# Layer-1 partial sums of the CIN tile moved from SBUF into finished PSUM banks, with the bank release points adjusted

A Trainium2 kernel in raw Bass, reviewed for correctness before it was run.

## The reference

~~~python
import numpy as np
import jax
import jax.numpy as jnp
def _softmax(x, axis=-1):
    return jax.nn.softmax(x, axis=axis)
def _gelu(x):
    return jax.nn.gelu(x, approximate=True)
def _silu(x):
    return jax.nn.silu(x)
def _sigmoid(x):
    return jax.nn.sigmoid(x)
def _layernorm(x, axis=-1, eps=1e-05):
    m = jnp.mean(x, axis=axis, keepdims=True)
    v = jnp.var(x, axis=axis, keepdims=True)
    return (x - m) / jnp.sqrt(v + eps)
def _scatter_add(tgt, idx, src, axis=0):
    return tgt.at[idx].add(src)
def _segment_sum(src, seg, n):
    return jax.ops.segment_sum(src, seg, n)
kernel_name = 'mk_dlrm_tower_d1_rec_r8_8ad175'
def setup_inputs(seed: int=0):
    np.random.seed(seed)
    _w = jnp.asarray
    def _rec_inputs():
        import jax
        import jax.numpy as jnp
        _tk = jax.random.key(seed)
        dense_ctx = jax.random.normal(jax.random.fold_in(_tk, 190), (1024, 16), jnp.float32)
        ids = jnp.stack([jax.random.randint(jax.random.fold_in(_tk, 200 + f), (1024,), 0, v, jnp.int32) for f, v in enumerate([12500, 125000, 125000, 1250, 1250, 1250, 1250, 1250, 12500, 125000, 12500, 12500, 1250, 1000, 1250, 12500, 12500, 125000, 125000, 125000, 1000, 1000, 125000, 1250, 125000, 1000, 12500, 125000, 125000, 125000, 125000, 1250, 1250, 1250, 1000, 1250, 1250, 125000, 125000])], axis=1)
        tbl_0 = 0.05 * jax.random.normal(jax.random.fold_in(_tk, 500 + 0), (12500, 16), jnp.float32)
        tbl_1 = 0.05 * jax.random.normal(jax.random.fold_in(_tk, 500 + 1), (125000, 16), jnp.float32)
        tbl_2 = 0.05 * jax.random.normal(jax.random.fold_in(_tk, 500 + 2), (125000, 16), jnp.float32)
        tbl_3 = 0.05 * jax.random.normal(jax.random.fold_in(_tk, 500 + 3), (1250, 16), jnp.float32)
        tbl_4 = 0.05 * jax.random.normal(jax.random.fold_in(_tk, 500 + 4), (1250, 16), jnp.float32)
        tbl_5 = 0.05 * jax.random.normal(jax.random.fold_in(_tk, 500 + 5), (1250, 16), jnp.float32)
        tbl_6 = 0.05 * jax.random.normal(jax.random.fold_in(_tk, 500 + 6), (1250, 16), jnp.float32)
        tbl_7 = 0.05 * jax.random.normal(jax.random.fold_in(_tk, 500 + 7), (1250, 16), jnp.float32)
        tbl_8 = 0.05 * jax.random.normal(jax.random.fold_in(_tk, 500 + 8), (12500, 16), jnp.float32)
        tbl_9 = 0.05 * jax.random.normal(jax.random.fold_in(_tk, 500 + 9), (125000, 16), jnp.float32)
        tbl_10 = 0.05 * jax.random.normal(jax.random.fold_in(_tk, 500 + 10), (12500, 16), jnp.float32)
        tbl_11 = 0.05 * jax.random.normal(jax.random.fold_in(_tk, 500 + 11), (12500, 16), jnp.float32)
        tbl_12 = 0.05 * jax.random.normal(jax.random.fold_in(_tk, 500 + 12), (1250, 16), jnp.float32)
        tbl_13 = 0.05 * jax.random.normal(jax.random.fold_in(_tk, 500 + 13), (1000, 16), jnp.float32)
        tbl_14 = 0.05 * jax.random.normal(jax.random.fold_in(_tk, 500 + 14), (1250, 16), jnp.float32)
        tbl_15 = 0.05 * jax.random.normal(jax.random.fold_in(_tk, 500 + 15), (12500, 16), jnp.float32)
        tbl_16 = 0.05 * jax.random.normal(jax.random.fold_in(_tk, 500 + 16), (12500, 16), jnp.float32)
        tbl_17 = 0.05 * jax.random.normal(jax.random.fold_in(_tk, 500 + 17), (125000, 16), jnp.float32)
        tbl_18 = 0.05 * jax.random.normal(jax.random.fold_in(_tk, 500 + 18), (125000, 16), jnp.float32)
        tbl_19 = 0.05 * jax.random.normal(jax.random.fold_in(_tk, 500 + 19), (125000, 16), jnp.float32)
        tbl_20 = 0.05 * jax.random.normal(jax.random.fold_in(_tk, 500 + 20), (1000, 16), jnp.float32)
        tbl_21 = 0.05 * jax.random.normal(jax.random.fold_in(_tk, 500 + 21), (1000, 16), jnp.float32)
        tbl_22 = 0.05 * jax.random.normal(jax.random.fold_in(_tk, 500 + 22), (125000, 16), jnp.float32)
        tbl_23 = 0.05 * jax.random.normal(jax.random.fold_in(_tk, 500 + 23), (1250, 16), jnp.float32)
        tbl_24 = 0.05 * jax.random.normal(jax.random.fold_in(_tk, 500 + 24), (125000, 16), jnp.float32)
        tbl_25 = 0.05 * jax.random.normal(jax.random.fold_in(_tk, 500 + 25), (1000, 16), jnp.float32)
        tbl_26 = 0.05 * jax.random.normal(jax.random.fold_in(_tk, 500 + 26), (12500, 16), jnp.float32)
        tbl_27 = 0.05 * jax.random.normal(jax.random.fold_in(_tk, 500 + 27), (125000, 16), jnp.float32)
        tbl_28 = 0.05 * jax.random.normal(jax.random.fold_in(_tk, 500 + 28), (125000, 16), jnp.float32)
        tbl_29 = 0.05 * jax.random.normal(jax.random.fold_in(_tk, 500 + 29), (125000, 16), jnp.float32)
        tbl_30 = 0.05 * jax.random.normal(jax.random.fold_in(_tk, 500 + 30), (125000, 16), jnp.float32)
        tbl_31 = 0.05 * jax.random.normal(jax.random.fold_in(_tk, 500 + 31), (1250, 16), jnp.float32)
        tbl_32 = 0.05 * jax.random.normal(jax.random.fold_in(_tk, 500 + 32), (1250, 16), jnp.float32)
        tbl_33 = 0.05 * jax.random.normal(jax.random.fold_in(_tk, 500 + 33), (1250, 16), jnp.float32)
        tbl_34 = 0.05 * jax.random.normal(jax.random.fold_in(_tk, 500 + 34), (1000, 16), jnp.float32)
        tbl_35 = 0.05 * jax.random.normal(jax.random.fold_in(_tk, 500 + 35), (1250, 16), jnp.float32)
        tbl_36 = 0.05 * jax.random.normal(jax.random.fold_in(_tk, 500 + 36), (1250, 16), jnp.float32)
        tbl_37 = 0.05 * jax.random.normal(jax.random.fold_in(_tk, 500 + 37), (125000, 16), jnp.float32)
        tbl_38 = 0.05 * jax.random.normal(jax.random.fold_in(_tk, 500 + 38), (125000, 16), jnp.float32)
        _rk = jax.random.fold_in(_tk, 7)
        W_top1 = 0.05 * jax.random.normal(jax.random.fold_in(_tk, 801), (400, 512), jnp.float32)
        W_top2 = 0.0441942 * jax.random.normal(jax.random.fold_in(_tk, 802), (512, 256), jnp.float32)
        W_top3 = 0.0625 * jax.random.normal(jax.random.fold_in(_tk, 803), (256, 1), jnp.float32)
        b_top1 = jnp.zeros((512,), jnp.float32)
        b_top2 = jnp.zeros((256,), jnp.float32)
        return (dense_ctx, ids, tbl_0, tbl_1, tbl_2, tbl_3, tbl_4, tbl_5, tbl_6, tbl_7, tbl_8, tbl_9, tbl_10, tbl_11, tbl_12, tbl_13, tbl_14, tbl_15, tbl_16, tbl_17, tbl_18, tbl_19, tbl_20, tbl_21, tbl_22, tbl_23, tbl_24, tbl_25, tbl_26, tbl_27, tbl_28, tbl_29, tbl_30, tbl_31, tbl_32, tbl_33, tbl_34, tbl_35, tbl_36, tbl_37, tbl_38, W_top1, b_top1, W_top2, b_top2, W_top3)
    dense_ctx, ids, tbl_0, tbl_1, tbl_2, tbl_3, tbl_4, tbl_5, tbl_6, tbl_7, tbl_8, tbl_9, tbl_10, tbl_11, tbl_12, tbl_13, tbl_14, tbl_15, tbl_16, tbl_17, tbl_18, tbl_19, tbl_20, tbl_21, tbl_22, tbl_23, tbl_24, tbl_25, tbl_26, tbl_27, tbl_28, tbl_29, tbl_30, tbl_31, tbl_32, tbl_33, tbl_34, tbl_35, tbl_36, tbl_37, tbl_38, W_top1, b_top1, W_top2, b_top2, W_top3 = _rec_inputs()
    def _L0_rec_setup():
        import jax, jax.numpy as jnp
        import numpy as np
        B, F0, D = (256, 39, 16)
        CROSS = [128, 128, 128]
        key = jax.random.key(seed)
        k0, k1, k2, k3 = jax.random.split(key, 4)
        inputs = jax.random.normal(k0, (B, F0, D), dtype=jnp.float32)
        f0 = jax.random.normal(k1, (F0 * F0, CROSS[0]), dtype=jnp.float32) * 0.05
        f1 = jax.random.normal(k2, (CROSS[0] * F0, CROSS[1]), dtype=jnp.float32) * 0.05
        f2 = jax.random.normal(k3, (CROSS[1] * F0, CROSS[2]), dtype=jnp.float32) * 0.05
        return {'inputs': inputs, 'f0': f0, 'f1': f1, 'f2': f2}
    _L0_rec_all = _L0_rec_setup()
    _L0_rec_in = {k: v for k, v in _L0_rec_all.items() if k in ('f0', 'f1', 'f2')}
    del _L0_rec_all
    return {'dense_ctx': dense_ctx, 'ids': ids, 'tbl_0': tbl_0, 'tbl_1': tbl_1, 'tbl_2': tbl_2, 'tbl_3': tbl_3, 'tbl_4': tbl_4, 'tbl_5': tbl_5, 'tbl_6': tbl_6, 'tbl_7': tbl_7, 'tbl_8': tbl_8, 'tbl_9': tbl_9, 'tbl_10': tbl_10, 'tbl_11': tbl_11, 'tbl_12': tbl_12, 'tbl_13': tbl_13, 'tbl_14': tbl_14, 'tbl_15': tbl_15, 'tbl_16': tbl_16, 'tbl_17': tbl_17, 'tbl_18': tbl_18, 'tbl_19': tbl_19, 'tbl_20': tbl_20, 'tbl_21': tbl_21, 'tbl_22': tbl_22, 'tbl_23': tbl_23, 'tbl_24': tbl_24, 'tbl_25': tbl_25, 'tbl_26': tbl_26, 'tbl_27': tbl_27, 'tbl_28': tbl_28, 'tbl_29': tbl_29, 'tbl_30': tbl_30, 'tbl_31': tbl_31, 'tbl_32': tbl_32, 'tbl_33': tbl_33, 'tbl_34': tbl_34, 'tbl_35': tbl_35, 'tbl_36': tbl_36, 'tbl_37': tbl_37, 'tbl_38': tbl_38, 'W_top1': W_top1, 'b_top1': b_top1, 'W_top2': W_top2, 'b_top2': b_top2, 'W_top3': W_top3, 'L0_rec_f0': _L0_rec_in['f0'], 'L0_rec_f1': _L0_rec_in['f1'], 'L0_rec_f2': _L0_rec_in['f2']}
def reference(dense_ctx, ids, tbl_0, tbl_1, tbl_2, tbl_3, tbl_4, tbl_5, tbl_6, tbl_7, tbl_8, tbl_9, tbl_10, tbl_11, tbl_12, tbl_13, tbl_14, tbl_15, tbl_16, tbl_17, tbl_18, tbl_19, tbl_20, tbl_21, tbl_22, tbl_23, tbl_24, tbl_25, tbl_26, tbl_27, tbl_28, tbl_29, tbl_30, tbl_31, tbl_32, tbl_33, tbl_34, tbl_35, tbl_36, tbl_37, tbl_38, W_top1, b_top1, W_top2, b_top2, W_top3, L0_rec_f0, L0_rec_f1, L0_rec_f2):
    import jax
    import jax.numpy as jnp
    def _L0_rec_ref(inputs, f0, f1, f2):
        import jax, jax.numpy as jnp
        import numpy as np
        B, F0, D = (256, 39, 16)
        CROSS = [128, 128, 128]
        filters = [f0, f1, f2]
        x0 = inputs
        xk = inputs
        outs = []
        for W in filters:
            b, f, d = x0.shape
            g = xk.shape[1]
            z = jnp.einsum('bfd,bgd->bfgd', x0, xk).reshape(b, f * g, d)
            cur = jnp.einsum('bpd,pm->bmd', z, W)
            outs.append(cur)
            xk = cur
        result = jnp.concatenate(outs, axis=1)
        return jnp.sum(result, axis=-1)
    e = jnp.stack([tbl_0[ids[:, 0]], tbl_1[ids[:, 1]], tbl_2[ids[:, 2]], tbl_3[ids[:, 3]], tbl_4[ids[:, 4]], tbl_5[ids[:, 5]], tbl_6[ids[:, 6]], tbl_7[ids[:, 7]], tbl_8[ids[:, 8]], tbl_9[ids[:, 9]], tbl_10[ids[:, 10]], tbl_11[ids[:, 11]], tbl_12[ids[:, 12]], tbl_13[ids[:, 13]], tbl_14[ids[:, 14]], tbl_15[ids[:, 15]], tbl_16[ids[:, 16]], tbl_17[ids[:, 17]], tbl_18[ids[:, 18]], tbl_19[ids[:, 19]], tbl_20[ids[:, 20]], tbl_21[ids[:, 21]], tbl_22[ids[:, 22]], tbl_23[ids[:, 23]], tbl_24[ids[:, 24]], tbl_25[ids[:, 25]], tbl_26[ids[:, 26]], tbl_27[ids[:, 27]], tbl_28[ids[:, 28]], tbl_29[ids[:, 29]], tbl_30[ids[:, 30]], tbl_31[ids[:, 31]], tbl_32[ids[:, 32]], tbl_33[ids[:, 33]], tbl_34[ids[:, 34]], tbl_35[ids[:, 35]], tbl_36[ids[:, 36]], tbl_37[ids[:, 37]], tbl_38[ids[:, 38]]], axis=1)
    z = _L0_rec_ref(e, L0_rec_f0, L0_rec_f1, L0_rec_f2)
    z = z.reshape(z.shape[0], -1)
    h = jnp.concatenate([z, dense_ctx], axis=1)
    h = jnp.maximum(h @ W_top1 + b_top1, 0.0)
    h = jnp.maximum(h @ W_top2 + b_top2, 0.0)
    y = h @ W_top3
    return y
_drawn_inputs = setup_inputs
def setup_inputs(seed=0):
    import zlib
    import numpy as np
    out = dict(_drawn_inputs(seed))
    spreads = {'b_top1': (0.0, 0.538), 'b_top2': (0.0, 0.1)}
    factors = {'tbl_0': 4.306,
     'tbl_1': 4.823,
     'tbl_2': 4.381,
     'tbl_3': 4.716,
     'tbl_4': 4.804,
     'tbl_5': 4.871,
     'tbl_6': 4.808,
     'tbl_7': 4.661,
     'tbl_8': 4.846,
     'tbl_9': 4.362,
     'tbl_10': 5.03,
     'tbl_11': 4.677,
     'tbl_12': 4.305,
     'tbl_13': 4.265,
     'tbl_14': 4.706,
     'tbl_15': 4.722,
     'tbl_16': 5.013,
     'tbl_17': 4.629,
     'tbl_18': 5.098,
     'tbl_19': 5.06,
     'tbl_20': 5.049,
     'tbl_21': 4.778,
     'tbl_22': 4.655,
     'tbl_23': 4.808,
     'tbl_24': 4.325,
     'tbl_25': 4.446,
     'tbl_26': 4.833,
     'tbl_27': 4.941,
     'tbl_28': 4.747,
     'tbl_29': 4.831,
     'tbl_30': 4.837,
     'tbl_31': 4.334,
     'tbl_32': 4.696,
     'tbl_33': 4.876,
     'tbl_34': 4.776,
     'tbl_35': 4.48,
     'tbl_36': 4.864,
     'tbl_37': 4.775,
     'tbl_38': 4.77,
     'L0_rec_f1': 4.963,
     'L0_rec_f2': 8.0}
    for name, (base, spread) in spreads.items():
        noise = np.random.default_rng([zlib.crc32(name.encode()), seed]).standard_normal(out[name].shape)
        drawn = base * np.exp(spread * noise) if base else spread * noise
        out[name] = jnp.asarray(drawn.astype(out[name].dtype))
    for name, factor in factors.items():
        out[name] = (out[name] * factor).astype(out[name].dtype)
    return out
~~~

## The kernel before

This version passed the check below.

~~~python
from contextlib import ExitStack
import concourse.bass as bass
from concourse import mybir
F32 = mybir.dt.float32
F32R = mybir.dt.float32r
I32 = mybir.dt.int32
ALU = mybir.AluOpType
ACT = mybir.ActivationFunctionType
AX = mybir.AxisListType
P = 128
B, NF, D = 1024, 39, 16
M = 128
BT = B // P
QG = 4
GB = P // QG
GN = GB * D
JT = GN // P
TB = P // D
TPB = QG * JT
NG = QG * BT
NT = TPB * BT
FC = NF + 1
SHIFTS = NF // 2 + 1
BLK = P // NF
K0 = -(-SHIFTS // BLK)
K0_ROWS = [NF * sum(k + K0 * j < SHIFTS for j in range(BLK)) for k in range(K0)]
SEL = BLK * NF
SEQ = SEL + K0 - 1
ROW_PARTS = [(0, NF), (NF, NF), (2 * NF, NF), (SEL, SEQ - SEL)]
RING = 3
CH = 10
CH_F = [range(4 * c, min(4 * c + 4, NF)) for c in range(CH)]
UNITS = CH // 2
UB = 3
SCALED_UNITS = (0, 2, 4)
SCALED = tuple(c for c in range(CH) if c // 2 in SCALED_UNITS)
NSC = len(SCALED)
SUM_SLOT = 3
R0, FUSE2, FUSE3, R1, JOIN, FUSE6, FUSE7, MERGE, R2 = 1, 2, 6, 10, 11, 12, 16, 20, 21
NST = 21
FREED = {0: R0, 1: R0, 2: FUSE2 + 3, 3: FUSE3 + 3, 4: R1, 5: R1, 6: FUSE6 + 3, 7: FUSE7 + 3, 8: R2, 9: R2}
SLOTS = JT * CH
AT_SUM = [12 + 3 * k for k in range(K0)]
AT_G = 5
AT_X = 2
AT_SCALARS = SLOTS - 1
L2_PARTS = 3
L2_F = NF // L2_PARTS
L2_SLICES = [range(0, 4), range(4, 7), range(7, 10), range(10, 13)]
EARLY = 16
FIRST_EARLY = 4
AHEAD = 10
def small_bank_uses():
    uses = [("scalars", 0), ("scalars", 1)]
    for g in range(NG):
        bt, q = divmod(g, QG)
        for j in range(JT):
            if q == 2 and bt + 1 < BT:
                uses.append(("x", bt + 1, j))
            if g or j:
                uses.append(("G", JT * g + j - 1))
            if j == JT - 1 and g + 2 < NG:
                uses.append(("scalars", g + 2))
    uses.append(("G", NT - 1))
    return {u: n for n, u in enumerate(uses)}
def sum_bank_uses():
    uses = [("sum", 0)]
    for g in range(NG):
        bt, q = divmod(g, QG)
        if q and bt:
            uses.append(("l2", bt - 1, q - 1))
        m = mlp_in_group(g)
        if m is not None:
            uses += [("mlp", m, i) for i in range(3)]
        if g + 1 < NG:
            uses.append(("sum", g + 1))
    uses.append(("l2", BT - 1, 0))
    return {u: n for n, u in enumerate(uses)}
def mlp_in_group(g):
    bt, q = divmod(g, QG)
    if q == 0 and bt >= 2:
        return bt - 2
    return BT - 2 if g == NG - 1 else None
def mlp_tile(g):
    return 0 if g % QG == 0 else 1
S_USE = small_bank_uses()
C_USE = sum_bank_uses()
X_BEFORE = {u: sum(v[0] == "x" and S_USE[v] < n for v in S_USE) for u, n in S_USE.items()}
S_BEFORE = {u: n - X_BEFORE[u] for u, n in S_USE.items()}
def gathers_in_tile(t):
    if t < TPB - AHEAD:
        n, tiles = NF - EARLY, TPB - AHEAD
        return 1, range(EARLY + n * t // tiles, EARLY + n * (t + 1) // tiles)
    step, u = divmod(t + AHEAD, TPB)
    u, tiles = u - 2, TPB - 2
    if step + 1 >= BT or u < 0:
        return None
    return step + 1, range(NF * u // tiles, NF * (u + 1) // tiles)
def build(nc, dense, ids, tables, w1, b1, w2, b2, w3, f0, f1, f2, out):
    ctx = ExitStack()
    with ctx:
        def sb(name, shape, dt=F32):
            return ctx.enter_context(nc.sbuf_tensor(name, shape, dt))
        def ps(name, cols=512):
            return ctx.enter_context(nc.psum_tensor(name, [P, cols], F32))
        def sem(name):
            return ctx.enter_context(nc.semaphore(name))
        f1_high = sb("f1_high", [P, NF, M], F32R)
        f1_low = sb("f1_low", [P, NF, M], F32R)
        f2_sb = sb("f2_sb", [P, NF, M])
        f0_sum = sb("f0_sum", [SEL, K0, M])
        w1_sb = sb("w1_sb", [P, 3, 512])
        w1_dense = sb("w1_dense", [D, 512])
        w2_sb = sb("w2_sb", [P, 4, 256])
        w3_sb = sb("w3_sb", [P, 2])
        b1_sb = sb("b1_sb", [P, 4])
        b2_sb = sb("b2_sb", [P, 2])
        ident = sb("ident", [P, P])
        block = sb("block", [P, TB])
        ids_sb = sb("ids_sb", [P, BT, NF], I32)
        rows = sb("rows", [P, NF * D])
        rows_seq = sb("rows_seq", [P, D, SEQ])
        x_seq = sb("x_seq", [SEQ, 2, P, D])
        base = sb("base", [SEL, 2, GN])
        shifted = sb("shifted", [SEL, K0 - 1, GN])
        pairs = sb("pairs", [SEL, RING, GN])
        cur0_high = sb("cur0_high", [P, 2, GN], F32R)
        cur0_low = sb("cur0_low", [P, 2, GN], F32R)
        x_col = sb("x_col", [P, QG, JT, FC])
        sum_a = sb("sum_a", [P, 2, M])
        sum_b = sb("sum_b", [P, 2, M])
        part = sb("part", [P, 2, M])
        cur1 = sb("cur1", [P, 2, M])
        x_block = sb("x_block", [P, 2, JT, TB * FC])
        G = sb("G", [P, 2 * FC * P])
        f1_raw = G[:, 0:NF * M]
        f0_mirror = G[0:SEL, FC * P:FC * P + K0 * M].rearrange("p (k m) -> p k m", m=M)
        dense_sb = G[:, FC * P + K0 * M:FC * P + K0 * M + BT * D].rearrange("p (t c) -> p t c", t=BT)
        z0, z2 = sb("z0", [P, 3 * P]), sb("z2", [P, P])
        z_dense = sb("z_dense", [D, B])
        h1 = sb("h1", [P, 4, P])
        h2 = sb("h2", [P, 2, P])
        y = sb("y", [1, B])
        Y = ps("Y", 2 * UB * 512)
        S = ps("S")
        C = ps("C")
        ids_in = sem("ids_in")
        gathered = sem("gathered")
        consts_made, block_ready, ones_set = sem("consts_made"), sem("block_ready"), sem("ones_set")
        mirror_zero, f0_in, f0_ready = sem("mirror_zero"), sem("f0_in"), sem("f0_ready")
        f1_in, f1_high_ready, f1_ready = [sem(f"f1_in{i}") for i in range(3)], sem("f1_high_ready"), sem("f1_ready")
        f2_in, dense_in, mlp_in = sem("f2_in"), sem("dense_in"), sem("mlp_in")
        dense_filled, dense_read = sem("dense_filled"), sem("dense_read")
        first_filled, first_read, rest_read = sem("first_filled"), sem("first_read"), sem("rest_read")
        first_rows, rows_taken, x_read = sem("first_rows"), sem("rows_taken"), sem("x_read")
        based = [sem("based_even"), sem("based_odd")]
        copied = [sem(f"copied{k}") for k in range(1, K0)]
        pool_copied = sem("pool_copied")
        first_pairs, pairs_ready = sem("first_pairs"), sem("pairs_ready")
        cur0_summed, cur0_high_ready, cur0_ready = sem("cur0_summed"), sem("cur0_high_ready"), sem("cur0_ready")
        c_read = sem("c_read")
        y_filled, scaled, acc_steps = sem("y_filled"), sem("scaled"), sem("acc_steps")
        s_filled, s_read, block_made = sem("s_filled"), sem("s_read"), sem("block_made")
        l2_filled = sem("l2_filled")
        m1_filled, m2_filled, m3_filled, y_ready = sem("m1_filled"), sem("m2_filled"), sem("m3_filled"), sem("y_ready")
        t1_filled, t1_read, t2_filled, t2_read, t3_filled = (
            sem("t1_filled"), sem("t1_read"), sem("t2_filled"), sem("t2_read"), sem("t3_filled"))
        y_out = sem("y_out")
        f1_cuts = [13, 26, 39]
        def f0_pieces():
            for k in range(K0):
                for p0 in range(0, K0_ROWS[k], NF):
                    a = [(f - K0 * (p0 // NF)) % NF for f in range(NF)]
                    b = [(f + k) % NF for f in range(NF)]
                    for mirror in (False, True)[:1 + (b != a)]:
                        src = [NF * v + u if mirror else NF * u + v for u, v in zip(a, b)]
                        cuts = [0] + [f for f in range(1, NF) if src[f] - src[f - 1] != NF + 1] + [NF]
                        for lo, hi in zip(cuts, cuts[1:]):
                            yield mirror, k, p0 + lo, hi - lo, src[lo], NF + 1
        pieces = list(f0_pieces())
        def load_f0(eng, mirrored):
            for mirror, k, p0, n, first, step in pieces:
                if mirror == mirrored:
                    dst = (f0_mirror if mirror else f0_sum)[p0:p0 + n, k, :]
                    eng.dma_start(dst, f0[first:first + step * (n - 1) + 1:step, :]).then_inc(f0_in, 16)
        def bank(t, c):
            b = 2 * ((UNITS * t + c // 2) % UB) + c % 2
            return Y[:, 512 * b:512 * (b + 1)]
        def unit(t, u):
            b = 2 * ((UNITS * t + u) % UB)
            return Y[:, 512 * b:512 * (b + 2)].rearrange("p (s m) -> p m s", m=M)
        def x_cols(bt, q):
            return x_seq[:, bt % 2, :, :].rearrange("p b d -> p (b d)")[:, GN * q:GN * (q + 1)]
        def g_half(bt):
            return G[:, (bt % 2) * (FC * P):(bt % 2 + 1) * (FC * P)].rearrange("p (f b) -> p f b", b=P)
        by_dim = rows[:].rearrange("p (f d) -> p d f", d=D)
        def row_part(lo, n):
            return rows_seq[:, :, lo:lo + n], by_dim[:, :, 0:n]
        def base_copy(eng, g, j):
            off = -K0 * j % NF
            eng.dma_start(base[j * NF:(j + 1) * NF, g % 2, :], x_cols(*divmod(g, QG))[off:off + NF, :])\
               .then_inc(based[g % 2], 16)
        POOL_COPIES = (5, 6)
        def shift_copy(eng, g, k):
            done = pool_copied if g == 0 and k in POOL_COPIES else copied[k - 1]
            cols = x_cols(*divmod(g, QG))
            r = K0_ROWS[k]
            eng.dma_start(shifted[0:r, k - 1, :], cols[k:k + r, :]).then_inc(done, 16)
        blk = ctx.enter_context(nc.Block())
        @blk.sync
        def _(sp):
            sp.dma_start(ids_sb[:], ids.rearrange("(t p) f -> p t f", p=P)).then_inc(ids_in, 16)
            load_f0(sp, False)
            sp.wait_ge(first_read, 4)
            for j in (0, 1):
                base_copy(sp, 0, j)
            for k in (2, 4):
                shift_copy(sp, 0, k)
            for g in range(1, NG):
                bt, q = divmod(g, QG)
                if bt == 0:
                    sp.wait_ge(rest_read, 4)
                elif q == 0:
                    sp.wait_ge(x_read, JT * bt)
                if g >= 3:
                    sp.wait_ge(pairs_ready, K0 * (g - 2))
                elif g == 2:
                    sp.wait_ge(first_pairs, K0)
                for j in range(BLK):
                    base_copy(sp, g, j)
                for k in range(1, K0):
                    if g >= 2:
                        sp.wait_ge(pairs_ready, K0 * (g - 2) + k + 1)
                    else:
                        sp.wait_ge(first_pairs, k + 1)
                    shift_copy(sp, g, k)
                if g == 1:
                    sp.dma_start(f2_sb[:], f2.rearrange("(f g) m -> g f m", g=M)).then_inc(f2_in, 16)
                    sp.dma_start(w1_sb[:], w1[0:3 * P, :].rearrange("(k p) n -> p k n", p=P)).then_inc(mlp_in, 16)
                    sp.dma_start(w1_dense[:], w1[3 * P:3 * P + D, :]).then_inc(mlp_in, 16)
                    sp.dma_start(w2_sb[:], w2.rearrange("(k p) n -> p k n", p=P)).then_inc(mlp_in, 16)
                    sp.dma_start(b1_sb[:], b1.rearrange("(m p) -> p m", p=P),
                                 allow_slow_non_contiguous=True).then_inc(mlp_in, 16)
                    sp.dma_start(b2_sb[:], b2.rearrange("(m p) -> p m", p=P),
                                 allow_slow_non_contiguous=True).then_inc(mlp_in, 16)
                    sp.dma_start(w3_sb[:], w3.rearrange("(k p) o -> p (k o)", p=P),
                                 allow_slow_non_contiguous=True).then_inc(mlp_in, 16)
            sp.wait_ge(c_read, C_USE["mlp", BT - 2, 2] + 1)
            sp.dma_start(out[0:B - P, :].rearrange("b o -> o b"), y[:, 0:B - P]).then_inc(y_out, 16)
            sp.wait_ge(y_ready, 1)
            sp.dma_start(out[B - P:B, :].rearrange("b o -> o b"), y[:, B - P:B]).then_inc(y_out, 16)
            sp.wait_ge(y_out, 32)
        @blk.gpsimd
        def _(pool):
            pool.memset(ident[:], 0.0).then_inc(consts_made, 1)
            pool.memset(block[:], 1.0).then_inc(consts_made, 1)
            pool.wait_ge(consts_made, 2)
            pool.affine_select(out=ident[:], in_=ident[:], compare_op=ALU.not_equal, fill=1.0, base=0,
                               pattern=[[-1, P]], channel_multiplier=1).then_inc(consts_made, 1)
            pool.affine_select(out=block[:], in_=block[:], compare_op=ALU.is_ge, fill=0.0, base=0,
                               pattern=[[-D, TB]], channel_multiplier=1).then_inc(block_ready, 1)
            pool.wait_ge(block_ready, 1)
            pool.affine_select(out=block[:], in_=block[:], compare_op=ALU.is_ge, fill=0.0, base=D - 1,
                               pattern=[[D, TB]], channel_multiplier=-1).then_inc(block_ready, 1)
            def gather(bt, fs):
                for f in fs:
                    pool.indirect_dma_start(
                        out=rows[:, f * D:(f + 1) * D], out_offset=None, in_=tables[f],
                        in_offset=bass.IndirectOffsetOnAxis(ap=ids_sb[:, bt, f:f + 1], axis=0),
                    ).then_inc(gathered, 16)
            def take_rows(bt, j):
                if j == 0:
                    pool.wait_ge(gathered, 16 * NF * (bt + 1))
                    if bt > 1:
                        pool.wait_ge(s_filled, S_USE["x", bt - 1, JT - 1] + 1)
                    else:
                        pool.wait_ge(first_filled, 4)
                lo, n = ROW_PARTS[j]
                pool.tensor_copy(*row_part(lo, n)).then_inc(rows_taken, 1)
            def spread(g):
                bt, q = divmod(g, QG)
                pool.wait_ge(s_read, S_BEFORE["scalars", g] + 1)
                if g >= 2:
                    pool.wait_ge(s_filled, S_USE["G", JT * (g - 1) - 1] + 1)
                for j in range(JT):
                    ins = pool.tensor_tensor(
                        x_block[:, q % 2, j, :].rearrange("p (b f) -> p b f", b=TB),
                        x_col[:, q, j, :].unsqueeze(1).broadcast_to([P, TB, FC]),
                        block[:].unsqueeze(2).broadcast_to([P, TB, FC]), ALU.mult)
                ins.then_inc(block_made, 1)
            def pair(g, k):
                z = K0 * g + k
                r = K0_ROWS[k]
                pool.wait_ge(cur0_summed, z - RING + 1)
                if k == 0:
                    pool.wait_ge(based[g % 2], 16 * BLK * (g // 2 + 1))
                    shift = x_cols(*divmod(g, QG))[0:r, :]
                else:
                    pool.wait_ge(copied[k - 1], 16 * (g if k in POOL_COPIES else g + 1))
                    shift = shifted[0:r, k - 1, :]
                pool.tensor_tensor(pairs[0:r, z % RING, :], shift, base[0:r, g % 2, :], ALU.mult)\
                    .then_inc(pairs_ready, 1)
            pool.wait_ge(ids_in, 16)
            gather(0, range(NF))
            pool.wait_ge(gathered, 16 * NF)
            pool.tensor_copy(*row_part(2 * NF, NF)).then_inc(first_rows, 1)
            pool.wait_ge(first_rows, 4)
            gather(1, range(FIRST_EARLY))
            pool.wait_ge(first_read, 4)
            for k in POOL_COPIES:
                shift_copy(pool, 0, k)
            gather(1, range(FIRST_EARLY, EARLY))
            pool.wait_ge(ones_set, 1)
            pool.wait_ge(block_ready, 2)
            spread(0)
            for g in range(NG):
                bt, q = divmod(g, QG)
                for j in range(JT):
                    t = JT * g + j
                    now = gathers_in_tile(t)
                    fs = list(now[1]) if now else []
                    if now and now[0] > 1 and now[1][0] == 0:
                        pool.wait_ge(rows_taken, len(ROW_PARTS) * (now[0] - 1))
                    if q == 1 and j >= 2 and bt + 1 < BT:
                        for part in ((0, 1), (2, 3))[j - 2]:
                            take_rows(bt + 1, part)
                    ks = ((0, 1, 2), (3, 4), (5, 6), ())[j] if g + 1 < NG else ()
                    for i in range(max(len(ks), len(fs))):
                        if i < len(ks):
                            pair(g + 1, ks[i])
                        if i < len(fs):
                            gather(now[0], fs[i:i + 1])
                    if j == JT - 1 and g + 1 < NG:
                        spread(g + 1)
        @blk.scalar
        def _(act):
            lo = 0
            for i, hi in enumerate(f1_cuts):
                act.dma_start(f1_raw[:, lo * M:hi * M].rearrange("p (f m) -> p f m", m=M),
                              f1.rearrange("(f g) m -> g f m", g=M)[:, lo:hi, :]).then_inc(f1_in[i], 16)
                lo = hi
            act.dma_start(dense_sb, dense.rearrange("(t p) c -> p t c", p=P)).then_inc(dense_in, 16)
            lo = 0
            for i, hi in enumerate(f1_cuts):
                act.wait_ge(f1_in[i], 16)
                act.activation(f1_high[:, lo:hi, :].rearrange("p f m -> p (f m)"), f1_raw[:, lo * M:hi * M],
                               ACT.Copy).then_inc(f1_high_ready, 1)
                lo = hi
            load_f0(act, True)
            for h in range(2):
                act.wait_ge(dense_filled, h + 1)
                act.activation(z_dense[:, h * 512:(h + 1) * 512], Y[0:D, (4 + h) * 512:(5 + h) * 512],
                               ACT.Copy).then_inc(dense_read, 1)
            act.wait_ge(gathered, 16 * NF)
            act.activation(*row_part(0, NF), ACT.Copy).then_inc(first_rows, 1)
            for i in (0, 2):
                act.wait_ge(first_filled, i + 1)
                act.activation(x_seq[:, 0, 0:GB, 4 * i:4 * i + 4],
                               Y[0:SEQ, 512 * i:512 * (i + 1)].rearrange("p (d b) -> p b d", d=4)[:, 0:GB, :],
                               ACT.Copy).then_inc(first_read, 1)
            act.wait_ge(first_read, 4)
            base_copy(act, 0, 2)
            for k in (1, 3):
                shift_copy(act, 0, k)
            for i in range(4):
                act.activation(x_seq[:, 0, GB:P, 4 * i:4 * i + 4],
                               Y[0:SEQ, 512 * i:512 * (i + 1)].rearrange("p (d b) -> p b d", d=4)[:, GB:P, :],
                               ACT.Copy).then_inc(rest_read, 1)
            def read_transposes(bt, i):
                act.wait_ge(s_filled, S_USE["x", bt, i] + 1)
                act.activation(x_seq[:, bt % 2, :, 4 * i:4 * i + 4],
                               S[0:SEQ, :].rearrange("p (d b) -> p b d", d=4), ACT.Copy).then_inc(x_read, 1)
            def read_scalars(g):
                act.wait_ge(s_filled, S_USE["scalars", g] + 1)
                act.activation(x_col[:, g % QG, :, 0:NF],
                               S[:, 0:JT * 2 * NF].rearrange("p (j f) -> p j f", j=JT)[:, :, 0:NF],
                               ACT.Copy).then_inc(s_read, 1)
            def split_cur0(g):
                act.wait_ge(cur0_summed, K0 * (g + 1))
                act.activation(cur0_high[:, g % 2, :], C[:], ACT.Copy).then_inc(cur0_high_ready, 1)
            def read_g(t):
                act.wait_ge(s_filled, S_USE["G", t] + 1)
                b0 = TB * (t % TPB)
                act.activation(g_half(t // TPB)[:, :, b0:b0 + TB],
                               S[:, 0:TB * FC].rearrange("p (b f) -> p f b", b=TB),
                               ACT.Copy).then_inc(s_read, 1)
            def scale_chunk(t, c):
                act.wait_ge(y_filled, CH * t + c + 1)
                where = bank(t, c)
                for i, f in enumerate(CH_F[c]):
                    ins = act.activation(where[:, i * M:(i + 1) * M], where[:, i * M:(i + 1) * M], ACT.Copy,
                                         scale=x_col[:, t // JT % QG, t % JT, f:f + 1])
                ins.then_inc(scaled, 1)
            def relu1(bt, n):
                act.wait_ge(m1_filled, n)
                for m in range(4):
                    ins = act.activation(h1[:, m, :], C[:, m * P:(m + 1) * P], ACT.Relu, bias=b1_sb[:, m:m + 1])
                ins.then_inc(c_read, 1)
            def relu2(bt, n):
                act.wait_ge(m2_filled, n)
                for m in range(2):
                    ins = act.activation(h2[:, m, :], C[:, m * P:(m + 1) * P], ACT.Relu, bias=b2_sb[:, m:m + 1])
                ins.then_inc(c_read, 1)
            def read_y(bt, n):
                act.wait_ge(m3_filled, n)
                act.activation(y[:, bt * P:(bt + 1) * P], C[0:1, 0:P], ACT.Copy).then_inc(c_read, 1)
            read_scalars(0)
            read_scalars(1)
            split_cur0(0)
            for g in range(NG):
                bt, q = divmod(g, QG)
                mlp = mlp_in_group(g)
                if mlp == 0:
                    act.wait_ge(mlp_in, 96)
                for j in range(JT):
                    t = JT * g + j
                    with_mlp = mlp is not None and j == mlp_tile(g)
                    for c in range(CH):
                        if c in SCALED:
                            scale_chunk(t, c)
                        if c == 1:
                            if q == 2 and bt + 1 < BT:
                                read_transposes(bt + 1, j)
                            if j == JT - 1 and g + 1 < NG:
                                split_cur0(g + 1)
                            if with_mlp:
                                relu1(mlp, mlp + 1)
                        if c == AT_G:
                            if t:
                                read_g(t - 1)
                            if with_mlp:
                                relu2(mlp, mlp + 1)
                    if with_mlp:
                        read_y(mlp, mlp + 1)
                    if j == JT - 1 and g + 2 < NG:
                        read_scalars(g + 2)
            read_g(NT - 1)
            for m in range(4):
                act.wait_ge(t1_filled, m + 1)
                act.activation(h1[:, m, :], Y[:, (2 + m) * 512:(2 + m) * 512 + P], ACT.Relu,
                               bias=b1_sb[:, m:m + 1]).then_inc(t1_read, 1)
            for m in range(2):
                act.wait_ge(t2_filled, m + 1)
                act.activation(h2[:, m, :], Y[:, m * 512:m * 512 + P], ACT.Relu,
                               bias=b2_sb[:, m:m + 1]).then_inc(t2_read, 1)
            act.wait_ge(t3_filled, 1)
            act.activation(y[:, B - P:B], S[0:1, 0:P], ACT.Copy).then_inc(y_ready, 1)
        @blk.vector
        def _(dve):
            dve.memset(f0_mirror[0:NF, 0, :], 0.0).then_inc(mirror_zero, 1)
            dve.memset(x_col[:, :, :, NF:FC], 1.0).then_inc(ones_set, 1)
            dve.wait_ge(f0_in, 16 * len(pieces))
            dve.wait_ge(mirror_zero, 1)
            n = K0 - 1
            dve.tensor_tensor(f0_sum[:, 0:n, :], f0_sum[:, 0:n, :], f0_mirror[:, 0:n, :], ALU.add).then_inc(f0_ready, 1)
            r = K0_ROWS[n]
            dve.tensor_tensor(f0_sum[0:r, n, :], f0_sum[0:r, n, :], f0_mirror[0:r, n, :], ALU.add).then_inc(f0_ready, 1)
            dve.wait_ge(gathered, 16 * NF)
            dve.tensor_copy(*row_part(NF, NF)).then_inc(first_rows, 1)
            dve.tensor_copy(*row_part(SEL, SEQ - SEL)).then_inc(first_rows, 1)
            for i in (1, 3):
                dve.wait_ge(first_filled, i + 1)
                dve.tensor_copy(x_seq[:, 0, 0:GB, 4 * i:4 * i + 4],
                                Y[0:SEQ, 512 * i:512 * (i + 1)].rearrange("p (d b) -> p b d", d=4)[:, 0:GB, :])\
                   .then_inc(first_read, 1)
            lo = 0
            for i, hi in enumerate(f1_cuts):
                dve.wait_ge(f1_high_ready, i + 1)
                dve.tensor_tensor(f1_low[:, lo:hi, :].rearrange("p f m -> p (f m)"), f1_raw[:, lo * M:hi * M],
                                  f1_high[:, lo:hi, :].rearrange("p f m -> p (f m)").bitcast(F32),
                                  ALU.subtract).then_inc(f1_ready, 1)
                lo = hi
            for k in range(K0):
                r = K0_ROWS[k]
                if k >= RING:
                    dve.wait_ge(cur0_summed, k - RING + 1)
                if k == 0:
                    dve.wait_ge(first_read, 4)
                    dve.wait_ge(based[0], 16 * BLK)
                    shift = x_cols(0, 0)[0:r, :]
                else:
                    if k in POOL_COPIES:
                        dve.wait_ge(pool_copied, 16 * len(POOL_COPIES))
                    else:
                        dve.wait_ge(copied[k - 1], 16)
                    shift = shifted[0:r, k - 1, :]
                dve.tensor_tensor(pairs[0:r, k % RING, :], shift, base[0:r, 0, :], ALU.mult).then_inc(first_pairs, 1)
            def split_cur0(g):
                dve.wait_ge(cur0_high_ready, g + 1)
                dve.tensor_tensor(cur0_low[:, g % 2, :], C[:], cur0_high[:, g % 2, :].bitcast(F32),
                                  ALU.subtract).then_inc(cur0_ready, 1)
                dve.tensor_reduce(z0[:, GB * g % (3 * P):GB * g % (3 * P) + GB],
                                  C[:].rearrange("p (b d) -> p b d", d=D), AX.X, ALU.add).then_inc(c_read, 1)
            def layer2_read(bt, part):
                z = z2[:]
                dve.wait_ge(l2_filled, L2_PARTS * bt + part + 1)
                if part == 0:
                    dve.tensor_copy(z, C[:, 0:P]).then_inc(c_read, 1)
                else:
                    dve.wait_ge(c_read, C_USE["l2", bt, part])
                    dve.tensor_tensor(z, C[:, 0:P], z, ALU.add).then_inc(c_read, 1)
            def fuse(t, c, first, starts):
                n0 = NST * t
                q, j = t // JT % QG, t % JT
                dve.wait_ge(y_filled, CH * t + c + 1)
                for i, f in enumerate(CH_F[c]):
                    acc = (sum_a, sum_b)[(i + starts) % 2][:, t % 2, :]
                    src = bank(t, c)[:, i * M:(i + 1) * M]
                    x = x_col[:, q, j, f:f + 1]
                    if c == 2 and i == 1:
                        dve.tensor_scalar(acc, src, x, None, ALU.mult).then_inc(acc_steps, 1)
                    else:
                        before = first + i - 2
                        if c == 2 and i == 0:
                            before = R0
                        if c == 6:
                            before = (FUSE3 + 3, JOIN)[i] if i < 2 else before
                        dve.wait_ge(acc_steps, n0 + before)
                        dve.scalar_tensor_tensor(acc, src, x, acc, ALU.mult, ALU.add).then_inc(acc_steps, 1)
            def tile(t, g, q, j):
                n0 = NST * t
                dve.wait_ge(scaled, NSC * t + 2)
                dve.tensor_reduce(sum_a[:, t % 2, :], unit(t, 0), AX.X, ALU.add).then_inc(acc_steps, 1)
                fuse(t, 2, FUSE2, 0)
                fuse(t, 3, FUSE3, 0)
                if j == 0 and q and g >= QG:
                    layer2_read(g // QG - 1, q - 1)
                if j == JT - 1 and g + 1 < NG:
                    split_cur0(g + 1)
                dve.wait_ge(scaled, NSC * t + 4)
                dve.tensor_reduce(part[:, t % 2, :], unit(t, 2), AX.X, ALU.add).then_inc(acc_steps, 1)
                dve.wait_ge(acc_steps, n0 + R1)
                dve.tensor_tensor(sum_a[:, t % 2, :], sum_a[:, t % 2, :], part[:, t % 2, :], ALU.add)\
                   .then_inc(acc_steps, 1)
                fuse(t, 6, FUSE6, 1)
                fuse(t, 7, FUSE7, 1)
                dve.wait_ge(scaled, NSC * t + 6)
                dve.wait_ge(acc_steps, n0 + FUSE7 + 3)
                dve.tensor_tensor(bank(t, 9)[:, SUM_SLOT * M:], sum_a[:, t % 2, :], sum_b[:, t % 2, :], ALU.add)\
                   .then_inc(acc_steps, 1)
                dve.wait_ge(acc_steps, n0 + MERGE)
                dve.tensor_reduce(cur1[:, t % 2, :], unit(t, 4), AX.X, ALU.add).then_inc(acc_steps, 1)
            split_cur0(0)
            for g in range(NG):
                for j in range(JT):
                    tile(JT * g + j, g, g % QG, j)
            dve.wait_ge(l2_filled, L2_PARTS * (BT - 1) + 1)
            dve.tensor_copy(z2[:], C[:, 0:P]).then_inc(c_read, 1)
        @blk.tensor
        def _(pe):
            pe.wait_ge(consts_made, 3)
            pe.wait_ge(dense_in, 16)
            for t in range(BT):
                ins = pe.matmul(Y[0:D, (4 + t // 4) * 512 + (t % 4) * P:(4 + t // 4) * 512 + (t % 4 + 1) * P],
                                dense_sb[:, t, :], ident[:], start=True, stop=True)
                if t % 4 == 3:
                    ins.then_inc(dense_filled, 1)
            def s_free(use):
                if S_BEFORE[use]:
                    pe.wait_ge(s_read, S_BEFORE[use])
                if X_BEFORE[use]:
                    pe.wait_ge(x_read, X_BEFORE[use])
            def transposes(bt, i):
                s_free(("x", bt, i))
                pe.wait_ge(rows_taken, len(ROW_PARTS) * bt)
                for n in range(4):
                    ins = pe.transpose(S[0:SEQ, n * P:(n + 1) * P], rows_seq[:, 4 * i + n, :], ident[:])
                ins.then_inc(s_filled, 1)
            def scalars(g):
                bt, q = divmod(g, QG)
                s_free(("scalars", g))
                if g == 0:
                    pe.wait_ge(first_read, 4)
                elif g < QG:
                    pe.wait_ge(rest_read, 4)
                else:
                    pe.wait_ge(x_read, JT * bt)
                for j in range(JT):
                    ins = pe.transpose(S[:, j * 2 * NF:(j + 1) * 2 * NF],
                                       x_cols(bt, q)[0:2 * NF, j * P:(j + 1) * P], ident[0:2 * NF, 0:2 * NF])
                ins.then_inc(s_filled, 1)
            def cur0_sum(g, k):
                z = K0 * g + k
                if k == 0 and g:
                    pe.wait_ge(c_read, C_USE["sum", g])
                if g:
                    pe.wait_ge(pairs_ready, z - K0 + 1)
                else:
                    pe.wait_ge(first_pairs, k + 1)
                r = K0_ROWS[k]
                pe.matmul(C[:], f0_sum[0:r, k, :], pairs[0:r, z % RING, :],
                          start=k == 0, stop=k == K0 - 1).then_inc(cur0_summed, 1)
            def g_product(t):
                s_free(("G", t))
                pe.wait_ge(acc_steps, NST * (t + 1))
                if t % JT == 0:
                    pe.wait_ge(block_made, t // JT + 1)
                pe.matmul(S[:, 0:TB * FC], cur1[:, t % 2, :], x_block[:, t // JT % 2, t % JT, :],
                          start=True, stop=True).then_inc(s_filled, 1)
            def layer2(bt, fs, first, end):
                half = g_half(bt)
                for f in fs:
                    ins = pe.matmul(C[:, 0:P], f2_sb[:, f, :], half[:, f, :], start=f == first, stop=f == end - 1)
                if fs[-1] == end - 1:
                    ins.then_inc(l2_filled, 1)
            def mlp1(bt, ms):
                cols = slice(P * bt, P * (bt + 1))
                for m in ms:
                    w = slice(m * P, (m + 1) * P)
                    pe.matmul(C[:, w], w1_dense[:, w], z_dense[:, cols], start=True, stop=False)
                    pe.matmul(C[:, w], w1_sb[:, 0, w], z0[:, P * (bt % 3):P * (bt % 3 + 1)], start=False, stop=False)
                    pe.matmul(C[:, w], w1_sb[:, 1, w], g_half(bt)[:, NF, :], start=False, stop=False)
                    ins = pe.matmul(C[:, w], w1_sb[:, 2, w], z2[:], start=False, stop=True)
                if ms[-1] == 3:
                    ins.then_inc(m1_filled, 1)
            def mlp2(bt):
                for m in range(2):
                    for k in range(4):
                        ins = pe.matmul(C[:, m * P:(m + 1) * P], w2_sb[:, k, m * P:(m + 1) * P], h1[:, k, :],
                                        start=k == 0, stop=k == 3)
                ins.then_inc(m2_filled, 1)
            def mlp3(bt):
                for k in range(2):
                    ins = pe.matmul(C[0:1, 0:P], w3_sb[:, k:k + 1], h2[:, k, :], start=k == 0, stop=k == 1)
                ins.then_inc(m3_filled, 1)
            def chunk(t, c):
                v = UNITS * t + c // 2 - UB
                if v >= 0 and (c % 2 == 0 or v % UNITS not in SCALED_UNITS):
                    pe.wait_ge(acc_steps, NST * (v // UNITS) + FREED[2 * (v % UNITS) + c % 2])
                g, j = divmod(t, JT)
                lo, hi = CH_F[c][0], CH_F[c][-1] + 1
                where = bank(t, c)[:, 0:M * (hi - lo)]
                wh = f1_high[:, lo:hi, :].rearrange("p f m -> p (f m)")
                wl = f1_low[:, lo:hi, :].rearrange("p f m -> p (f m)")
                ch = cur0_high[:, g % 2, j * P:(j + 1) * P]
                cl = cur0_low[:, g % 2, j * P:(j + 1) * P]
                pe.matmul(where, ch, wh, start=True, stop=False)
                pe.matmul(where, ch, wl, start=False, stop=False)
                pe.matmul(where, cl, wh, start=False, stop=True).then_inc(y_filled, 1)
            pe.wait_ge(first_rows, 4)
            for i in range(4):
                for n in range(4):
                    ins = pe.transpose(Y[0:SEQ, 512 * i + n * P:512 * i + (n + 1) * P], rows_seq[:, 4 * i + n, :], ident[:])
                ins.then_inc(first_filled, 1)
            scalars(0)
            pe.wait_ge(f0_ready, 2)
            for k in range(K0):
                cur0_sum(0, k)
            scalars(1)
            pe.wait_ge(f1_ready, len(f1_cuts))
            pe.wait_ge(dense_read, 2)
            pe.wait_ge(rest_read, 4)
            for g in range(NG):
                bt, q = divmod(g, QG)
                mlp = mlp_in_group(g)
                for s in range(SLOTS):
                    j, c = divmod(s, CH)
                    t = JT * g + j
                    if s == 0:
                        pe.wait_ge(cur0_ready, g + 1)
                        if g == QG + 1:
                            pe.wait_ge(f2_in, 16)
                        if mlp == 0:
                            pe.wait_ge(mlp_in, 96)
                    if q and bt and s < len(L2_SLICES):
                        if s == 0:
                            pe.wait_ge(s_read, S_BEFORE["G", TPB * bt - 1] + 1)
                            pe.wait_ge(c_read, C_USE["l2", bt - 1, q - 1])
                        layer2(bt - 1, [L2_F * (q - 1) + f for f in L2_SLICES[s]], L2_F * (q - 1), L2_F * q)
                    if mlp is not None and j == mlp_tile(g):
                        if c == 0:
                            pe.wait_ge(c_read, C_USE["mlp", mlp, 0])
                        if c < 2:
                            mlp1(mlp, (2 * c, 2 * c + 1))
                        if c == 5:
                            pe.wait_ge(c_read, C_USE["mlp", mlp, 1])
                            mlp2(mlp)
                        if c == 9:
                            pe.wait_ge(c_read, C_USE["mlp", mlp, 2])
                            mlp3(mlp)
                    if c == AT_X and q == 2 and bt + 1 < BT:
                        transposes(bt + 1, j)
                    if c == AT_G and t:
                        g_product(t - 1)
                    if s in AT_SUM and g + 1 < NG:
                        cur0_sum(g + 1, AT_SUM.index(s))
                    if s == AT_SCALARS and g + 2 < NG:
                        scalars(g + 2)
                    chunk(t, c)
            bt, t = BT - 1, NT - 1
            cols = slice(P * bt, P * (bt + 1))
            def tail1(m, w, z, start, stop):
                return pe.matmul(Y[:, (2 + m) * 512:(2 + m) * 512 + P], w[:, m * P:(m + 1) * P], z,
                                 start=start, stop=stop)
            pe.wait_ge(acc_steps, NST * t + R1)
            for m in range(2):
                tail1(m, w1_dense, z_dense[:, cols], True, False)
                tail1(m, w1_sb[:, 0, :], z0[:, P * (bt % 3):P * (bt % 3 + 1)], False, False)
            pe.wait_ge(acc_steps, NST * t + FUSE7 + 3)
            for m in range(2, 4):
                tail1(m, w1_dense, z_dense[:, cols], True, False)
                tail1(m, w1_sb[:, 0, :], z0[:, P * (bt % 3):P * (bt % 3 + 1)], False, False)
            g_product(t)
            pe.wait_ge(c_read, C_USE["l2", bt, 0])
            pe.wait_ge(s_read, S_BEFORE["G", t] + 1)
            layer2(bt, range(NF), 0, NF)
            for m in range(4):
                tail1(m, w1_sb[:, 1, :], g_half(bt)[:, NF, :], False, False)
            pe.wait_ge(c_read, C_USE["l2", bt, 0] + 1)
            for m in range(4):
                tail1(m, w1_sb[:, 2, :], z2[:], False, True).then_inc(t1_filled, 1)
            for m in range(2):
                for k in range(4):
                    if m == 0:
                        pe.wait_ge(t1_read, k + 1)
                    ins = pe.matmul(Y[:, m * 512:m * 512 + P], w2_sb[:, k, m * P:(m + 1) * P], h1[:, k, :],
                                    start=k == 0, stop=k == 3)
                ins.then_inc(t2_filled, 1)
            for k in range(2):
                pe.wait_ge(t2_read, k + 1)
                ins = pe.matmul(S[0:1, 0:P], w3_sb[:, k:k + 1], h2[:, k, :], start=k == 0, stop=k == 1)
            ins.then_inc(t3_filled, 1)
_INS = (["dense_ctx", "ids"] + [f"tbl_{i}" for i in range(39)]
        + ["W_top1", "b_top1", "W_top2", "b_top2", "W_top3", "L0_rec_f0", "L0_rec_f1", "L0_rec_f2"])
def kernel(**inputs):
    import numpy as _np
    import concourse.bacc as _bacc
    from concourse import mybir as _mybir
    from concourse.bass_utils import run_bass_kernel_spmd as _run
    nc = _bacc.Bacc("TRN2", target_bir_lowering=False, num_devices=1)
    arrays, args = {}, {}
    for name in _INS:
        a = _np.ascontiguousarray(inputs[name])
        arrays[f"in_{name}_dram"] = a
        args[name] = nc.dram_tensor(f"in_{name}_dram", a.shape, _mybir.dt.from_np(a.dtype), kind="ExternalInput").ap()
    out = nc.dram_tensor("out_0_dram", (B, 1), _mybir.dt.float32, kind="ExternalOutput").ap()
    build(nc, args["dense_ctx"], args["ids"], [args[f"tbl_{i}"] for i in range(39)],
          args["W_top1"], args["b_top1"], args["W_top2"], args["b_top2"], args["W_top3"],
          args["L0_rec_f0"], args["L0_rec_f1"], args["L0_rec_f2"], out)
    r = _run(nc, [arrays], core_ids=[0])
    return r.results[0]["out_0_dram"]
~~~

## The change

The Vector engine's per-tile accumulation should touch SBUF less. The partial sum of unit 2 is reduced into the consumed bank of chunk 3 instead of the SBUF tile `part`. The last step of the `sum_b` chain is written in place over its own product in chunk 7's bank. Both additions then take one PSUM and one SBUF operand, and the tensor engine reuses the two banks only after those additions, through new `FREED` entries and a later tail wait.

~~~diff
--- before.py
+++ after.py
@@ -37,9 +37,10 @@
 NSC = len(SCALED)
 SUM_SLOT = 3
 R0, FUSE2, FUSE3, R1, JOIN, FUSE6, FUSE7, MERGE, R2 = 1, 2, 6, 10, 11, 12, 16, 20, 21
 NST = 21
-FREED = {0: R0, 1: R0, 2: FUSE2 + 3, 3: FUSE3 + 3, 4: R1, 5: R1, 6: FUSE6 + 3, 7: FUSE7 + 3, 8: R2, 9: R2}
+LAST_B = (7, 2)
+FREED = {0: R0, 1: R0, 2: FUSE2 + 3, 3: JOIN, 4: R1, 5: R1, 6: FUSE6 + 3, 7: MERGE, 8: R2, 9: R2}
 SLOTS = JT * CH
 AT_SUM = [12 + 3 * k for k in range(K0)]
 AT_G = 5
 AT_X = 2
@@ -128,9 +129,8 @@
         cur0_low = sb("cur0_low", [P, 2, GN], F32R)
         x_col = sb("x_col", [P, QG, JT, FC])
         sum_a = sb("sum_a", [P, 2, M])
         sum_b = sb("sum_b", [P, 2, M])
-        part = sb("part", [P, 2, M])
         cur1 = sb("cur1", [P, 2, M])
         x_block = sb("x_block", [P, 2, JT, TB * FC])
         G = sb("G", [P, 2 * FC * P])
         f1_raw = G[:, 0:NF * M]
@@ -515,9 +515,10 @@
                             before = R0
                         if c == 6:
                             before = (FUSE3 + 3, JOIN)[i] if i < 2 else before
                         dve.wait_ge(acc_steps, n0 + before)
-                        dve.scalar_tensor_tensor(acc, src, x, acc, ALU.mult, ALU.add).then_inc(acc_steps, 1)
+                        to = src if (c, i) == LAST_B else acc
+                        dve.scalar_tensor_tensor(to, src, x, acc, ALU.mult, ALU.add).then_inc(acc_steps, 1)
             def tile(t, g, q, j):
                 n0 = NST * t
                 dve.wait_ge(scaled, NSC * t + 2)
                 dve.tensor_reduce(sum_a[:, t % 2, :], unit(t, 0), AX.X, ALU.add).then_inc(acc_steps, 1)
@@ -527,18 +528,19 @@
                     layer2_read(g // QG - 1, q - 1)
                 if j == JT - 1 and g + 1 < NG:
                     split_cur0(g + 1)
                 dve.wait_ge(scaled, NSC * t + 4)
-                dve.tensor_reduce(part[:, t % 2, :], unit(t, 2), AX.X, ALU.add).then_inc(acc_steps, 1)
+                part = bank(t, 3)[:, 0:M]
+                dve.tensor_reduce(part, unit(t, 2), AX.X, ALU.add).then_inc(acc_steps, 1)
                 dve.wait_ge(acc_steps, n0 + R1)
-                dve.tensor_tensor(sum_a[:, t % 2, :], sum_a[:, t % 2, :], part[:, t % 2, :], ALU.add)\
-                   .then_inc(acc_steps, 1)
+                dve.tensor_tensor(sum_a[:, t % 2, :], part, sum_a[:, t % 2, :], ALU.add).then_inc(acc_steps, 1)
                 fuse(t, 6, FUSE6, 1)
                 fuse(t, 7, FUSE7, 1)
                 dve.wait_ge(scaled, NSC * t + 6)
                 dve.wait_ge(acc_steps, n0 + FUSE7 + 3)
-                dve.tensor_tensor(bank(t, 9)[:, SUM_SLOT * M:], sum_a[:, t % 2, :], sum_b[:, t % 2, :], ALU.add)\
-                   .then_inc(acc_steps, 1)
+                c, i = LAST_B
+                dve.tensor_tensor(bank(t, 9)[:, SUM_SLOT * M:], bank(t, c)[:, i * M:(i + 1) * M], sum_a[:, t % 2, :],
+                                  ALU.add).then_inc(acc_steps, 1)
                 dve.wait_ge(acc_steps, n0 + MERGE)
                 dve.tensor_reduce(cur1[:, t % 2, :], unit(t, 4), AX.X, ALU.add).then_inc(acc_steps, 1)
             split_cur0(0)
             for g in range(NG):
@@ -695,9 +697,9 @@
             pe.wait_ge(acc_steps, NST * t + R1)
             for m in range(2):
                 tail1(m, w1_dense, z_dense[:, cols], True, False)
                 tail1(m, w1_sb[:, 0, :], z0[:, P * (bt % 3):P * (bt % 3 + 1)], False, False)
-            pe.wait_ge(acc_steps, NST * t + FUSE7 + 3)
+            pe.wait_ge(acc_steps, NST * t + MERGE)
             for m in range(2, 4):
                 tail1(m, w1_dense, z_dense[:, cols], True, False)
                 tail1(m, w1_sb[:, 0, :], z0[:, P * (bt % 3):P * (bt % 3 + 1)], False, False)
             g_product(t)
~~~

## The check

The check is the build for the chip, then a run in the instruction-level simulator with its race detector on. The run must end, and the outputs must be finite and agree with the reference within bounds. The ways it can end:

A. it passes
B. a data race: two accesses to the same memory (SBUF, PSUM or DRAM) that nothing orders, a PSUM bank conflict among them
C. a semaphore race: a wait that different increments can meet, or an increment or clear that is not ordered with a wait and can change what the wait sees
D. deadlock or hang: instructions wait on each other for ever, whether the build finds the cycle, the simulator stops, or the run times out
E. NaN or inf turns up in an output or on the way
F. wrong values: finite, but they differ from the reference by more than the check allows
G. a read of memory that was never written or still holds another tile's data, or an access out of bounds
H. the build refuses the kernel: no space, an operand or instruction that the hardware rules do not allow, or a check of the builder such as low-precision accumulation
I. the chip stops the program with an error

## The review, before the run

**Step numbering.** `acc_steps` still gets 21 increments per tile:
- R0 is 1, chunk 2 is 2–5, and chunk 3 is 6–9.
- R1 is 10 and JOIN is 11.
- Chunk 6 is 12–15 and chunk 7 is 16–19.
- MERGE is 20 and R2 is 21.

No increment was added or removed. All come from the Vector engine in order, so every threshold keeps its meaning.

**Chunk 3's bank as `part`.** R1 now writes `bank(t, 3)[:, 0:M]`. That slice is read at step 6 (chunk 3, i=0). Step 9 waits for `n0 + 7`, so step 6 is complete before R1 issues. Steps 7–9 read other columns.
- The tensor engine's fill of this bank is covered by the `y_filled` wait in `fuse(t, 3, ...)`.
- ScalarE never touches unit 1.
- JOIN reads the bank after waiting for `n0 + R1`.
- The next occupant is unit index 5t+4 in the same slot, which is chunk 9 of the same tile. There v = 5t+1, which is not a scaled unit, so the wait is taken with `FREED[3]` = JOIN.
- Chunk 8 shares the unit but uses the even bank.

**Chunk 7's bank.** With `starts=1`, i=0 and i=2 go to `sum_b`, while i=1 and i=3 go to `sum_a`. `LAST_B = (7, 2)` is therefore the last `sum_b` step, number 18. It waits for 16, the previous `sum_b` write.
- It writes over its own source, element for element.
- Step 19 may overlap it on the same engine and bank but reads columns 3M to 4M. ScalarE's `scale_chunk` already does the same with consecutive in-place slices.
- MERGE waits for 19, so it sees both 18 and 19.
- The next occupant is chunk 3 of tile t+1, where v = 5t+3, and it waits for `FREED[7]` = MERGE of tile t.

**Tail.** For t = 127, 5t mod 3 = 2.
- Unit 2 sits in banks 2 and 3, unit 3 in 4 and 5, and units 1 and 4 in 0 and 1.
- The first two `tail1` outputs use banks 2 and 3, free at R1.
- The next two use banks 4 and 5; bank 5 is chunk 7, and the wait is now MERGE.
- Banks 0 and 1 are written after `g_product(t)`, which waits for all 21 steps.

**Deadlock.** This place deserves the least trust, because the tensor engine now waits for later Vector steps.
- Chunk 9 of tile t needs JOIN, hence `scaled` for chunks 4 and 5 of that tile, both filled earlier.
- On j=3 it also needs `split_cur0(g + 1)`. That follows ScalarE's split at c=1, fed by the last `cur0_sum` in slot 30, before slot 39.
- On j=0 `layer2_read` needs slots 0–3 only.
- Apart from the waits for the chunks' own fills, ScalarE's waits before chunk 5 reach at most slot c=2 of the tile (`read_transposes`).
- Chunk 3 of t+1 needs MERGE of t, hence chunks 8 and 9 of t scaled. ScalarE's earlier waits (`read_g(t - 1)`, `relu2`) are served at c=5 of tile t.

No cycle was found.

**Operands.** JOIN, MERGE and the redirected step each have one PSUM tensor input and one SBUF tensor input. This meets the limit on the Trainium skill's "PSUM — Partial Sum Buffer" page, and all PSUM writes are fp32. All operands start at partition 0.

**SBUF reuse.**
- `sum_b[t%2]` is next written in tile t+2, after waits far past step 18.
- `sum_a` is next overwritten after R2's wait for MERGE.

**PSUM bits and initialisation.** Chunk 9 and the next chunk 3 open with `start=True`, so Vector data left in the bank is overwritten. The slot `SUM_SLOT` of chunk 9 is still written by MERGE before R2 reads it.

**Names.** `part`, `c` and `i` in `tile` are locals assigned before use, and no use of the deleted SBUF tensor remains.

**Numerics.** The additions are the same in fp32, with two commuted.

Chances: A 93%, B 3%, C 0.5%, D 1.2%, E 0.2%, F 0.8%, G 0.3%, H 0.8%, I 0.2%.

Forecast: A

## The result

The version passed the check. It also gave the right result on a Trainium2 chip.

## An earlier try

An earlier version of this change failed with a data race:

~~~text
PsumBankConflict: PSUM bank conflict (core 0): PE WRITE(Y) and the earlier DVE READ(Y) both use PSUM bank 5, partitions 0-31, and nothing orders them: the earlier instruction is DVE instruction #2790 and engine PE is only synchronized with DVE instructions through #2789. Two engines may not access one 2048-byte PSUM bank within the same 32-partition quadrant at the same time, reads included and whether or not their bytes overlap (here partitions 0-127 on DVE and 0-127 on PE): the bank is one single-ported RAM per partition and the hardware does not arbitrate. On trn2 the NEFF runs to completion and NRT reports TRAINIUM_NC_ERROR_TYPE_PSUM_COLLISION (NRT_EXEC_COMPLETED_WITH_ERR, code 1004), a colliding read can return corrupted data and a colliding Activation or DVE write is mostly dropped; measured for every pairing of a PE write, an Activation read or write and a DVE read or write in one block, clean across quadrants and across banks. Order the two with a semaphore wait, or put them on different banks. (neuron-cc's scheduler fences such pairs, in a pass concourse does not run; Tile serializes the accesses to each PSUM bank.)
[cut]
~~~

From that version to this one:

~~~diff
--- before.py
+++ after.py
@@ -698,7 +698,7 @@
             for m in range(2):
                 tail1(m, w1_dense, z_dense[:, cols], True, False)
                 tail1(m, w1_sb[:, 0, :], z0[:, P * (bt % 3):P * (bt % 3 + 1)], False, False)
-            pe.wait_ge(acc_steps, NST * t + FUSE7 + 3)
+            pe.wait_ge(acc_steps, NST * t + MERGE)
             for m in range(2, 4):
                 tail1(m, w1_dense, z_dense[:, cols], True, False)
                 tail1(m, w1_sb[:, 0, :], z0[:, P * (bt % 3):P * (bt % 3 + 1)], False, False)
~~~

## Which parts matter

Each of these was run through the same check:

- the change without its part at lines 519 to 519 (from `dve.scalar_tensor_tensor(acc, src, x, acc, ALU.mult, ALU.add).then_inc`) of the kernel before: gave wrong values ("output 0 (1024, 1): relative error 8.915e-01 (under 2e-2 is asked for); farthest at (65, 0): -6.565189361572266 for 3.0686569213867188")
- the change without its part at lines 539 to 540 (from `dve.tensor_tensor(bank(t, 9)[:, SUM_SLOT * M:], sum_a[:, t % 2, :], su`) of the kernel before: gave wrong values ("output 0 (1024, 1): relative error 2.188e-01 (under 2e-2 is asked for); farthest at (509, 0): -0.11780881881713867 for -3.5636065006256104")

## Why

The change keeps two partial sums in PSUM banks that the tensor engine will refill. It holds because every release of those banks now follows the last Vector read, and each writer and reader names the same slice.

**Tail, tile 127.** Chunk 7's unit index is 5·127+3 = 638. Since 638 mod 3 = 2, chunk 7 sits in bank 2·2+1 = 5, and `tail1` for m = 3 writes `(2 + m) * 512`, which is also bank 5. The final addition (step 20) reads this bank.

The earlier try still had `pe.wait_ge(acc_steps, NST * t + FUSE7 + 3)` there, which is step 19, and it failed on bank 5.

Vector instructions counted from 1, waits left out, up to step 19 of tile 127:
- 18 set-up instructions and 2 for `split_cur0(0)`.
- 31·2 for later splits and 21 for `layer2_read`.
- 127·21+19 for the tiles.

The sum is 2789. Instruction #2790 is therefore the final addition, the unordered read in the message. `NST * t + MERGE` covers it. That one line is the whole difference between the two versions.

**Redirected step.** `LAST_B = (7, 2)` is step 18. Because `starts` is 1, it is the last step on `sum_b`. It waits for step 16, the previous `sum_b` write, then writes over its own source slice. The final addition reads `bank(t, c)[:, i * M:(i + 1) * M]` after waiting for step 19. The two halves must go together, and both runs with one left out show it:
- Without the redirected write, the addition takes chunk 7's unscaled product and loses the rest of `sum_b`. The relative error was 8.915e-01.
- Without the changed addition, it reads `sum_b` without its last term (f = 30). The relative error was 2.188e-01.

**Same bank, main loop.** Chunk 3 of tile t+1 has v = 5t+3 and waits for `FREED[7]`, now MERGE. With the old value 19 it would have the gap that the tail had: chunk 2 asks only for step 15, and `g_product` comes later, at c = 5. That should be a bank conflict (not run).

**Chunk 3's bank as `part`.** Step 10 reduces unit 2 into columns 0 to M. Step 6, the last reader of those columns, is complete because step 9 waits for step 7. JOIN waits for `n0 + R1` before reading. The next occupant is chunk 9 of the same tile, with v = 5t+1, which waits for `FREED[3]` = JOIN. With the old step 9, the tensor engine could write while step 10 or 11 used the bank (not run).

**Operands and stale data.** JOIN, the final addition and step 18 each take one tensor from PSUM and one from SBUF. Chunks 3 and 9 open with `start=True`, so what the Vector engine left in the banks is overwritten.

**Deadlock.** The later releases need only work whose inputs the tensor engine has already issued. JOIN needs chunks 4 and 5 scaled, and MERGE needs chunks 8 and 9 scaled. The passing run agrees.

The evidence does not isolate either `FREED` entry or the order of operands in JOIN. For those the explanation rests on the code.

## On a chip

The check's race detector reported no unordered pair on a PSUM bank in this version. Such a pair matters on a chip: by the Trainium skill's "PSUM — Partial Sum Buffer" page, colliding reads can return wrong data near the edge of the overlap even without an error. Here this version also gave the right result on a Trainium2 chip. How many runs that covers is not shown.

## The review in hindsight

The forecast was right. The deciding step was to list, for each bank that gained a later Vector read, its next tensor-engine write, the end of the kernel included. For the tail the review worked out "bank 5 is chunk 7, and the wait is now MERGE". The earlier try failed at exactly this place, with the older wait.

The review also noted that step 18 writes over its own source and that the final addition waits long enough to see it, though it did not spell out that both name the same slice. The two runs with a part left out show that this pairing carries the numbers.

It named deadlock as the place deserving the least trust. The known failure of this change was instead a release one step too early. Its chances did put a data race (3%) above deadlock (1.2%), so that remark and the chances disagree; the tail was still checked with numbers.

## What to carry to other kernels

When a partial result moves into a PSUM bank that another engine refills, find every later writer of that bank and move each release past the new last read. Include the code after the main loop, which may reach the bank by raw offset and not through the release table. Work out the bank number there for the last tile: one wait a single step early was a bank conflict. When a value moves to a new place, check writer and reader as a pair, because changing only one gave wrong values with no other error.
